# A change to a kernel

A Trainium2 kernel in raw Bass. Each change is traced through the code before it is run; then its result is given, and at the end why.

## The inputs

From the reference program:

~~~python
kernel_name = 'mk_gnn_preln_d2_gnn_r8_4cfd62'
~~~

The reference program's inputs, by name, type and shape:

~~~text
x: float32 [6250, 128]
src: int32 [200000]
dst: int32 [200000]
edge_attr_64: float32 [200000, 64]
edge_weight: float32 [200000]
L0_gnn_We1: float32 [64, 128]
L0_gnn_be1: float32 [128]
L0_gnn_We2: float32 [128, 128]
L0_gnn_be2: float32 [128]
L0_gnn_Wt: float32 [1, 128]
L0_gnn_bt: float32 [128]
L0_gnn_Wn1: float32 [256, 128]
L0_gnn_bn1: float32 [128]
L0_gnn_Wn2: float32 [128, 128]
L0_gnn_bn2: float32 [128]
L1_gnn_W1: float32 [128, 128]
L1_gnn_b1: float32 [128]
L1_gnn_W2: float32 [128, 128]
L1_gnn_b2: float32 [128]
~~~

## The kernel

This version passes the check below. Parts that the changes do not touch are left out, as marked.

~~~python
from contextlib import ExitStack
import concourse.bass as bass
from concourse import mybir
F32 = mybir.dt.float32
F32R = mybir.dt.float32r
BF16 = mybir.dt.bfloat16
F16 = mybir.dt.float16
I32 = mybir.dt.int32
ALU = mybir.AluOpType
ACT = mybir.ActivationFunctionType
AX = mybir.AxisListType
P = 128
D = 128
K_EDGE = 64
N_NODES = 6250
N_EDGES = 200000
EPS = 1e-5
NT = -(-N_NODES // P)
GT = 7
NG = NT // GT
N_PAD = NT * P
assert NG * GT == NT
TB = 4
BLK = TB * P
RING = 4
NPAIR = -(-N_EDGES // (2 * BLK * RING)) * RING
NBODY = NPAIR // RING
NB = 2 * NPAIR
NTILE = NB * TB
E_PAD = NTILE * P
W_LOG2 = 6
W = 1 << W_LOG2
ACC = N_PAD + W
NBP = 98
NBJ = NB // NBP
# ... lines 36 to 39 left out
assert TAIL in (0, 32, 64, 96)
CW = 10
# ... lines 42 to 45 left out
NCB = 28
NWIN = CB * NCB
C_NODES = NWIN * CW
# ... lines 49 to 53 left out
NP3 = 3
ZK = NP3 * NP3
def gnn_program(nc, x, ea, ew, src, src_tiles, dst_tiles, dst_blocks, We1, be1, We2, be2, Wt, bt, Wn1, bn1, Wn2, bn2,
                W1, b1, W2, b2, out):
    ctx = ExitStack()
    with ctx:
        def sb(name, shape, dt=F32):
            return ctx.enter_context(nc.sbuf_tensor(name, shape, dt))
        def sem(name):
            return ctx.enter_context(nc.semaphore(name))
# ... lines 64 to 73 left out
        xs = sb("xs", [P, NT, D])
        nodes = sb("nodes", [P, NT, D])
        acc = sb("acc", [P, 2, ACC])
        stats = sb("stats", [P, NT, 6])
# ... lines 78 to 80 left out
        rstd = sb("rstd", [P, NT])
        shift = sb("shift", [P, NT])
        count_n = sb("count_n", [P, NT])
        we1 = sb("we1", [P, D])
        we2 = sb("we2", [P, D])
        wn1a = sb("wn1a", [P, D])
        wn1b = sb("wn1b", [P, D])
        wn2 = sb("wn2", [P, D])
        w1 = sb("w1", [P, D])
        w2 = sb("w2", [P, D])
        cols = sb("cols", [P, 4])
        be1_c, be2_c, bt_c, b1_c = (cols[:, i:i + 1] for i in range(4))
        bn1_r = sb("bn1_r", [P, D])
        bn2_r = sb("bn2_r", [P, D])
        b2_r = sb("b2_r", [P, D])
        wt_f = sb("wt_f", [ZK, D])
        wt_p = sb("wt_p", [ZK, NP3, D], BF16)
        wt9 = sb("wt9", [ZK, D], BF16)
        ones = sb("ones", [P, P], F32R)
        iota_s = sb("iota_s", [P, W])
        EC = E_PAD // P
# ... lines 102 to 106 left out
        ew_f, ew_p, ea_s, ew_s, hid = (arena[:, a:b] for a, b in zip(cuts, cuts[1:]))
        ew_p = ew_p.bitcast(BF16).rearrange("p (i c) -> p i c", i=NP3)
# ... lines 109 to 125 left out
        base_all = sb("base_all", [P, NB], I32)
        base_now = sb("base_now", [1, NB], I32)
        great_all = sb("great_all", [P, NB], I32)
        params = sb("params", [1, 4], I32)
        blk_up = sb("blk_up", [1, NB])
# ... lines 131 to 140 left out
        rel = sb("rel", [P, NTILE])
        idx = sb("idx", [P, RING, 2 * TB], I32)
        RROW = RING * 2 * TB * D
        big = sb("big", [P, RROW * NP3 // 2])
        assert RROW * NP3 // 2 == RROW + 2 * TB * D + 2 * BLK
        rows = big[:, 0:RROW].rearrange("p (u q t d) -> p u q t d", u=RING, q=2, t=TB)
        msg_flat = big[:, RROW:RROW + 2 * TB * D]
        msg = msg_flat.rearrange("p (q t d) -> p q t d", q=2, t=TB)
        tw = big[:, RROW + 2 * TB * D:RROW + 2 * TB * D + 2 * BLK].rearrange("p (q c) -> p q c", q=2)
        rows1 = big[:, :].bitcast(BF16).rearrange("p (u q t i d) -> p u q t i d", u=RING, q=2, t=TB, i=NP3)
# ... lines 151 to 165 stand in the diff
        ps = ctx.enter_context(nc.psum_tensor("ps", [P, 8 * BANK], F32))
        p_hid = [ps[:, q * BANK:(q + 1) * BANK] for q in (0, 1)]
        p_z = ps[:, 2 * BANK:3 * BANK]
        p_ef = [ps[:, q * BANK:(q + 1) * BANK] for q in (3, 4)]
        p_pre = [ps[:, q * BANK:(q + 1) * BANK] for q in (5, 6)]
        p_agg = ps[:, 7 * BANK:7 * BANK + 4 * W].rearrange("p (q s w) -> p q s w", q=2, s=2)
        p_iota = ps[:, 7 * BANK + 4 * W:7 * BANK + 5 * W]
# ... lines 173 to 180 stand in the diff
        dst_loaded = sem("dst_loaded")
        ew_loaded = sem("ew_loaded")
        consts_made = sem("consts_made")
        base_made = sem("base_made")
        base_stored = sem("base_stored")
        base_loaded = sem("base_loaded")
        sweeps_made = sem("sweeps_made")
# ... lines 188 to 193 stand in the diff
        stats_made = sem("stats_made")
        normed = sem("normed")
        turned = sem("turned")
        stage2_made = sem("stage2_made")
        prod_made = sem("prod_made")
        nodes_made = sem("nodes_made")
        xh_made = sem("xh_made")
# ... lines 201 to 222 left out
        x1_chain = sem("x1_chain")
        x1_stats = sem("x1_stats")
        out_chain = sem("out_chain")
        counts_moved = sem("counts_moved")
        acc_staged = sem("acc_staged")
        upd_mm = sem("upd_mm")
        x1_made = sem("x1_made")
        normed1 = sem("normed1")
        staged1 = sem("staged1")
        turned1 = sem("turned1")
        acc1_made = sem("acc1_made")
# ... lines 234 to 239 left out
        tile_up_made = sem("tile_up_made")
# ... lines 241 to 256 left out
        hid2_mm = sem("hid2_mm")
        hid2_made = sem("hid2_made")
        out_mm = sem("out_mm")
        out_made = sem("out_made")
        out_stored = sem("out_stored")
        N_PARAMS = 16
# ... lines 263 to 271 left out
        def group(ap, g):
            return ap[:, bass.ds(g * GT, GT)]
        def acc_group(g, which=0):
            v = acc[:, which, 0:N_PAD].rearrange("f (p t) -> f t p", t=NT)
            return v[:, bass.ds(g * GT, GT), :]
        @block.sync
        def _(sp):
# ... lines 279 to 285 left out
            for to, of in ((wn1a, Wn1[0:D, :]), (wn1b, Wn1[D:2 * D, :]), (we2, We2), (wn2, Wn2), (w1, W1), (w2, W2)):
                sp.dma_start(to[:, :], of).then_inc(params_loaded, 16)
            for q in (0, 1):
                sp.dma_start(we1[q * K_EDGE:(q + 1) * K_EDGE, :], We1).then_inc(params_loaded, 16)
            with nc.allow_non_contiguous_dma(reason="four bias columns"):
                for i, b in enumerate((be1, be2, bt, b1)):
                    sp.dma_start(cols[:, i:i + 1], b.rearrange("(p a) -> p a", a=1)).then_inc(params_loaded, 16)
            for to, b in ((bn1_r, bn1), (bn2_r, bn2), (b2_r, b2)):
                sp.dma_start(to[:, :], b.rearrange("(a d) -> a d", a=1).to_broadcast([P, D])).then_inc(params_loaded, 16)
            sp.dma_start(wt_f[:, :], Wt.to_broadcast([ZK, D])).then_inc(params_loaded, 16)
            sp.dma_start(ew_f, ew).then_inc(ew_loaded, 16)
            sp.wait_ge(base_made, 2)
            sp.dma_start(base_d.rearrange("(p j) -> p j", j=NBJ), least[:, :]).then_inc(base_stored, 16)
            sp.dma_start(great_d.rearrange("(p j) -> p j", j=NBJ), great[:, :]).then_inc(base_stored, 16)
# ... lines 300 to 306 left out
            sp.dma_start(great_all[:, :], great_one.to_broadcast([P, NB])).then_inc(base_loaded, 16)
            sp.dma_start(base_all[:, :], one_row.to_broadcast([P, NB])).then_inc(base_loaded, 16)
            sp.wait_ge(ew_split, 2)
            for k in range(NP3):
                for i in range(NP3):
                    sp.dma_start(ew_rows[NP3 * k + i, :].rearrange("(p c) -> p c", p=P), ew_p[:, i, :])\
                      .then_inc(ew_stored, 16)
                sp.dma_start(wt9[NP3 * k:NP3 * k + NP3, :], wt_p[NP3 * k:NP3 * k + NP3, k, :])\
# ... lines 315 to 321 stand in the diff
                sp.dma_start(to[0:NWIN, :], of.rearrange("(a n) -> a n", a=1).to_broadcast([NWIN, NTILE]))\
                  .then_inc(tile_ends_loaded, 16)
            sp.wait_ge(ew_stored, 16 * ZK)
            sp.wait_ge(sweeps_made, 1)
            sweeps, start, total, bodies = load_params(sp)
            ew_v = ew_rows.rearrange("k (n q c) -> k n q c", q=2, c=BLK)
            with sp.Fori(0, sweeps) as s:
                with sp.Fori(0, NBODY) as b:
                    for u in range(RING):
                        pair = b * RING + u
                        sp.wait_ge(slot_free, s * NPAIR + b * RING + u + 1)
                        sp.dma_start(idx[:, u, :], src[bass.ds(pair, 1), :, :].rearrange("a p t -> p (a t)"))\
                          .then_inc(idx_loaded[u], 16)
                        sp.dma_start(ea_s[:, u, :], ea[bass.ds(pair, 1), :, :].rearrange("a p c -> p (a c)"))\
# ... lines 336 to 342 left out
            sp.wait_ge(acc_added, sweeps * NB)
            sp.dma_start(src_i, src_tiles).then_inc(src_loaded, 16)
            sp.dma_start(count_n[:, :], acc[0:1, 1, 0:N_PAD].rearrange("a (p t) -> a p t", t=NT)).then_inc(counts_moved, 16)
            t1 = table1.rearrange("(p t) d -> p t d", t=NT)
            for g in range(NG):
                sp.wait_ge(parts_made, g + 1)
                sp.dma_start(t1[:, g * GT:(g + 1) * GT, :], parts[:, g % 2].rearrange("p t i d -> p t (i d)"))\
# ... lines 350 to 352 left out
            with sp.Fori(0, sweeps) as s:
                with sp.Fori(0, bodies) as b:
                    done = sp.snap(body, min_val=0, max_val=MAX_SWEEPS * NBODY)
                    for u in range(RING):
                        pair = body_at(start, b) * RING + u
                        sp.wait_ge(slot1_free, done * RING + u + 1)
                        sp.dma_start(idx[:, u, :], src[bass.ds(pair, 1), :, :].rearrange("a p t -> p (a t)"))\
                          .then_inc(idx1_loaded[u], 16)
# ... lines 361 to 367 stand in the diff
        def _(pool):
            pool.memset(ident[:, :], 0.0).then_inc(consts_made, 1)
            pool.memset(ones[:, :].bitcast(F32), 1.0).then_inc(consts_made, 1)
            pool.iota(iota_s[:, :], pattern=[[1, W]], base=0, channel_multiplier=0,
                      allow_small_or_imprecise_dtypes=True).then_inc(consts_made, 1)
            for to, pattern, base, step in ((iota_b, [[1, P]], 0, 0), (iota_k, [[1, CK]], 0, 0),
                                            (blk_up, [[1, NB]], 1, 0),
                                            (win_low, [[0, 1]], 0, CW), (win_off, [[CK, NWIN]], 0, 0)):
                pool.iota(to[:, :], pattern=pattern, base=base, channel_multiplier=step,
                          allow_small_or_imprecise_dtypes=True).then_inc(consts_made, 1)
            pool.memset(zeros[:, :], 0.0).then_inc(consts_made, 1)
# ... lines 379 to 384 stand in the diff
                with pool.Fori(0, times) as b:
                    for u in range(RING):
                        pool.wait_ge(free, b * RING + u + 1)
                        pool.wait_ge(loaded[u], b * 16 + 16)
                        pool.sem_inc(pairs_begun, 1)
                        for q in (0, 1):
                            for t in range(TB):
                                at = q * TB + t
                                pool.indirect_dma_start(
                                    to(u, q, t), None, table,
# ... lines 395 to 408 stand in the diff
        @block.scalar
        def _(act):
            def root(which):
                act.wait_ge(var_made, which)
# ... lines 413 to 426 stand in the diff
            def sigmoid(q, n):
                act.wait_ge(z_done, n)
                act.activation(tw[:, q, :], p_z, ACT.Sigmoid, bias=bt_c).then_inc(tw_made, 1)
            def hidden(q, n):
                act.wait_ge(hid_mm, n)
                act.activation(hid[:, q, :], p_hid[q], ACT.Relu, bias=be1_c).then_inc(hid_made, 1)
            def message(q, n):
                act.wait_ge(pre_made, n)
                m = msg[:, q, :, :].rearrange("p t d -> p (t d)")
                act.activation(m, m, ACT.Relu).then_inc(msg_made, 1)
# ... lines 437 to 448 left out
            act.wait_ge(params_loaded, 16 * N_PARAMS)
            for u in range(RING):
                pair_step(0, u, u == 0)
            with act.Fori(1, sweeps * NBODY) as b:
                for u in range(RING):
                    pair_step(b, u, False)
# ... lines 455 to 463 stand in the diff
                for u in range(GT):
                    t = g * GT + u
                    i = act.activation(nodes[:, t, :],
                                       xs[:, t, :], ACT.Relu,
                                       bias=shift[:, t:t + 1], scale=rstd[:, t:t + 1])
# ... lines 469 to 472 left out
                act.activation(parts[:, g % 2, :, 0, :], nodes[:, g * GT:(g + 1) * GT, :], ACT.Copy).then_inc(parts_first, 1)
            def move_windows(k, half, windows):
                for i in windows:
                    act.wait_ge(c_built, k * CB + i + 1)
                    act.activation(c_sums[half].rearrange("p a (i n) -> p i n a", i=CB)[:, i, :, :],
                                   p_c[i % 2].rearrange("p (n a) -> p n a", a=NT), ACT.Copy).then_inc(c_moved, 1)
            def move_rows(batches):
                act.wait_ge(c_done, batches + 1)
                act.activation(c_rows[:, :], p_cs, ACT.Copy).then_inc(c_staged, 1)
            move_windows(0, 0, range(CB))
            with act.Fori(0, (NCB - 2) // 2) as kk:
# ... lines 484 to 488 left out
                    move_windows(k, (1 + j) % 2, [CB - 1])
            act.wait_ge(c_done, NCB - 1)
            move_windows(NCB - 1, (NCB - 1) % 2, range(CB - 1))
# ... lines 492 to 517 stand in the diff
            def weight_product(u, q):
                pe.matmul(p_z, wt9[:, :], ew_s[:, u, q, :], start=True, stop=True).then_inc(z_done, 1)
            def hidden_product(u, q):
# ... lines 521 to 525 left out
            def message_product(q, n):
                pe.wait_ge(ef_made, n)
                for t in range(TB):
                    i = pe.matmul(p_pre[q][:, t * D:(t + 1) * D], ef[:, q, t * P:(t + 1) * P], wn1b[:, :],
                                  start=True, stop=True)
                i.then_inc(pre_mm, 1)
            def aggregate(n):
                pe.wait_ge(msg_made, n)
                pe.wait_ge(hot_made, n)
                for q in (0, 1):
                    for t in range(TB):
# ... lines 537 to 543 stand in the diff
                n = b * (2 * RING) + 2 * u
                pe.wait_ge(in_loaded[u], b * 32 + 32)
                weight_product(u, 0)
# ... lines 547 to 551 left out
                edge_product(1, n + 2)
                if not first:
                    aggregate(n)
# ... lines 555 to 580 stand in the diff
            def sum_rows(b, u):
                n = b * (2 * RING) + 2 * u
                pe.wait_ge(hot1_made, n + 2)
                for q in (0, 1):
                    pe.wait_ge(gathered1[u][q], b * (16 * TB) + 16 * TB)
                    for t in range(TB):
                        for p in range(NP3):
                            i = pe.matmul(p_agg[:, q, 0, :], rows1[:, u, q, t, p, :], hot1[:, q, t, :],
                                          start=(t == 0 and p == 0), stop=(t == TB - 1 and p == NP3 - 1))
# ... lines 590 to 592 left out
            def count_window(k, i):
                entry = pe.value_load(win_row[0:1, bass.ds(k + i * NCB, 1)], min_val=0, max_val=VISIT * (MAX_VISITS + 1) - 1)
# ... lines 595 to 617 left out
            def turn_rows(batches):
                pe.wait_ge(c_staged, batches + 1)
                pe.wait_ge(c_added, batches)
                pe.sem_inc(turns_begun, 1)
                pe.transpose(p_cst, c_rows[:, :], ident[0:CROW, 0:CROW]).then_inc(c_turned, 1)
            pe.wait_ge(win_loaded, 16)
            pe.wait_ge(normed1, NG)
# ... lines 625 to 633 left out
            with pe.Fori(0, (NCB - 2) // 2) as kk:
                for j in (0, 1):
                    batch(kk * 2 + (1 + j), (1 + j) % 2, False)
            batch(NCB - 1, (NCB - 1) % 2, False)
            for i in range(CB - 1):
                row_sums(NCB, (NCB - 1) % 2, i)
            turn_rows(NCB)
            with pe.Fori(NCB, total) as b:
# ... lines 642 to 658 stand in the diff
            def chain(instruction):
                step[0] += 1
# ... lines 661 to 667 stand in the diff
            chain(dve.tensor_reduce(tleast[:, :, :], by_tile, AX.X, ALU.min))
            chain(dve.tensor_reduce(tgreat[:, :, :], by_tile, AX.X, ALU.max))
# ... lines 670 to 686 stand in the diff
                chain(dve.tensor_tensor(half[:, :], m_even, m_odd, ALU.subtract))
                chain(dve.tensor_tensor(var[:, :], s_even, s_odd, ALU.add))
                settle()
                chain(dve.tensor_scalar(mean[:, :], mean[:, :], 0.5, None, ALU.mult))
                chain(dve.tensor_scalar(half[:, :], half[:, :], 0.5, None, ALU.mult))
                settle()
                chain(dve.tensor_tensor(half[:, :], half[:, :], half[:, :], ALU.mult))
                settle()
                chain(dve.scalar_tensor_tensor(out=var[:, :], in0=var[:, :], scalar=1.0 / D, in1=half[:, :],
                                               op0=ALU.mult, op1=ALU.add))
                settle()
                dve.tensor_scalar(var[:, :], var[:, :], EPS, None, ALU.add).then_inc(var_made, 1)
                dve.wait_ge(root_made, which)
                chain(dve.reciprocal(rstd[:, :], var[:, :]))
                settle()
                dve.scalar_tensor_tensor(out=shift[:, :], in0=mean[:, :], scalar=-1.0, in1=rstd[:, :],
                                         op0=ALU.mult, op1=ALU.mult).then_inc(stats_made, 1)
            for g in range(NG):
                dve.wait_ge(x_loaded[g], 16)
                for t in range(g * GT, (g + 1) * GT):
                    i = dve.bn_stats(stats[:, t, :], xs[:, t, :])
# ... lines 708 to 725 stand in the diff
            settle()
            chain(dve.tensor_tensor(cand_row, cand_row, blk_up[0:1, :], ALU.add))
            chain(dve.tensor_reduce(params[:, 0:1], span_row, AX.X, ALU.max))
            settle()
            chain(dve.tensor_scalar(cand_row, cand_row, 1.0, None, ALU.subtract))
            chain(dve.tensor_scalar(params[:, 0:1], params[:, 0:1], W_LOG2, None, ALU.logical_shift_right))
            settle()
            chain(dve.tensor_reduce(params[:, 1:2], cand_row, AX.X, ALU.min))
            chain(dve.tensor_scalar(params[:, 0:1], params[:, 0:1], 1, None, ALU.add))
            settle()
            chain(dve.tensor_scalar(params[:, 1:2], params[:, 1:2], 3, None, ALU.logical_shift_right))
            settle()
            chain(dve.tensor_scalar(params[:, 1:2], params[:, 1:2], NBODY - NCB - 1, None, ALU.min))
            settle()
# ... lines 740 to 745 stand in the diff
            def first_windows():
                chain(dve.tensor_copy(base_now[:, :], base_all[0:1, :]))
                chain(dve.tensor_tensor(rel[:, :].rearrange("p (n t) -> p n t", t=TB),
                                        dst_t[:, :].rearrange("p (n t) -> p n t", t=TB),
                                        base_all[:, :].rearrange("p (n a) -> p n a", a=1).to_broadcast([P, NB, TB]),
                                        ALU.subtract))
                settle()
                chain(dve.memset(rel[:, FULL_TILES + (TAIL > 0):NTILE], -float(2 * N_PAD)))
                if TAIL:
                    chain(dve.memset(rel[TAIL:P, FULL_TILES:FULL_TILES + 1], -float(2 * N_PAD)))
                settle()
            def next_windows(done, n):
                dve.tensor_scalar(rel[:, :], rel[:, :], float(W), None, ALU.subtract).then_inc(done, 1)
                dve.tensor_scalar(base_now[:, :], base_now[:, :], W, N_PAD, ALU.add, ALU.min).then_inc(done, 1)
                dve.wait_ge(done, n * 2 + 2)
                dve.sem_inc(windows_moved, 1)
            iota_t = p_iota.rearrange("p (a w) -> p a w", a=1).to_broadcast([P, TB, W])
            def one_hot(to, b, u, q):
                at = b * (RING * 2 * TB) + (2 * u + q) * TB
                r = rel[:, bass.ds(at, TB)].rearrange("p (t a) -> p t a", a=1).to_broadcast([P, TB, W])
# ... lines 766 to 771 stand in the diff
            dve.wait_ge(tile_up_made, 1)
            chain(dve.tensor_copy(low, win_low[w, :]))
            chain(dve.tensor_scalar(high, win_low[w, :], float(CW - 1), None, ALU.add))
            settle()
            chain(dve.tensor_scalar(meets[w, :], tleast_all[w, :], high, None, ALU.is_le))
            settle()
            chain(dve.scalar_tensor_tensor(out=meets[w, :], in0=tgreat_all[w, :], scalar=low, in1=meets[w, :],
                                           op0=ALU.is_ge, op1=ALU.mult))
            settle()
            chain(dve.scalar_tensor_tensor(out=firsts[w, :], in0=tile_up[w, :], scalar=-float(NTILE + 1), in1=meets[w, :],
                                           op0=ALU.add, op1=ALU.mult))
            settle()
            chain(dve.tensor_reduce(first, firsts[w, :], AX.X, ALU.min))
# ... lines 785 to 801 left out
            dve.tensor_tensor(win_i[w, :], n, first, ALU.add).then_inc(win_made, 1)
            def window_base(blk):
                return dve.value_load(base_now[0:1, bass.ds(blk, 1)], min_val=0, max_val=N_PAD)
            def add_sums(total, blk, pairs):
                starts = [window_base(blk + q) for q in (0, 1)]
                dve.wait_ge(agg_mm, pairs)
                for q, at in enumerate(starts):
                    to = acc[:, :, bass.ds(at, W)]
                    dve.wait_ge(acc_added, total + q)
                    dve.tensor_tensor(to, p_agg[:, q, :, :], to, ALU.add).then_inc(acc_added, 1)
            def pair_step(s, b, u, first):
                total = s * NB + b * (2 * RING) + 2 * u
                for q in (0, 1):
                    dve.wait_ge(ef_mm, total + q + 1)
                    dve.wait_ge(tw_made, total + q + 1)
                    dve.scalar_tensor_tensor(out=ef[:, q, :], in0=p_ef[q], scalar=be2_c, in1=tw[:, q, :],
                                             op0=ALU.add, op1=ALU.mult).then_inc(ef_made, 1)
                if not first:
                    add_sums(total - 2, b * (2 * RING) + 2 * u - 2, s * NPAIR + b * RING + u)
                for q in (0, 1):
                    one_hot(hot, b, u, q).then_inc(hot_made, 1)
                for q in (0, 1):
                    dve.wait_ge(pre_mm, total + q + 1)
                    dve.wait_ge(gathered[u][q], (s * NBODY + b) * (16 * TB) + 16 * TB)
                    dve.tensor_tensor(msg[:, q, :, :].rearrange("p t d -> p (t d)"), p_pre[q],
                                      rows[:, u, q, :, :].rearrange("p t d -> p (t d)"), ALU.add)\
                       .then_inc(pre_made, 1)
                dve.wait_ge(pre_made, total + 2)
                dve.sem_inc(slot_free, 1)
            with dve.Fori(0, sweeps) as s:
                for u in range(RING):
                    pair_step(s, 0, u, u == 0)
                with dve.Fori(1, NBODY) as b:
                    for u in range(RING):
                        pair_step(s, b, u, False)
# ... lines 837 to 862 stand in the diff
                    dve.wait_ge(parts_made, g)
                dve.tensor_tensor(left, nodes[:, g * GT:(g + 1) * GT, :], parts[:, g % 2, :, 0, :], ALU.subtract)\
                   .then_inc(parts_chain, 1)
                dve.wait_ge(parts_chain, 2 * g + 1)
                dve.tensor_copy(parts[:, g % 2, :, 1, :], left).then_inc(parts_chain, 1)
                dve.wait_ge(parts_chain, 2 * g + 2)
# ... lines 869 to 877 stand in the diff
                dve.wait_ge(slot1_free, pairs + RING)
                for q, at in enumerate(starts):
                    to = acc[:, 0, bass.ds(at, W)]
                    dve.wait_ge(acc1_added, total + q)
                    dve.tensor_tensor(to, p_agg[:, q, 0, :], to, ALU.add).then_inc(acc1_added, 1)
# ... lines 883 to 888 left out
            chain(dve.tensor_scalar(src_b, src_i, 1.0 / NT, 0.5 / NT - 0.5, ALU.mult, ALU.add))
            settle()
# ... lines 891 to 931 left out
            dve.sem_inc(c_hot_free, 2)
            dve.sem_inc(c_moved, 2)
            dve.sem_inc(c_added, 1)
            acc_c = acc[:, 0, 0:C_NODES].rearrange("p (i k n) -> p k i n", k=NCB, n=CW)
            def add_rows(batches):
                dve.wait_ge(c_turned, batches)
                to = acc_c[:, bass.ds(batches - 1, 1), :, :].rearrange("p a i n -> p (a i) n")
                dve.tensor_tensor(to, p_cst.rearrange("p (i n) -> p i n", i=CB), to, ALU.add).then_inc(c_added, 1)
# ... lines 940 to 951 left out
            dve.wait_ge(acc1_added, NCB * (2 * RING))
            add_rows(NCB)
            with dve.Fori(NCB, bodies) as b:
                for u in range(RING):
                    pair_hots(body_at(start, b), u)
                    pair_sums(b, body_at(start, b), u, NCB + 1)
            with dve.If(sweeps > 1):
                body = dve.alloc_register("body")
                dve.reg_mov(body, bodies)
                with dve.Fori(1, sweeps) as s:
                    done = dve.snap(body, min_val=0, max_val=MAX_SWEEPS * NBODY)
                    dve.wait_ge(acc1_added, done * (2 * RING))
                    next_windows(rel1_made, s - 1)
                    with dve.Fori(0, bodies) as b:
                        done = dve.snap(body, min_val=0, max_val=MAX_SWEEPS * NBODY)
                        for u in range(RING):
# ... lines 968 to 982 stand in the diff
    from concourse.bass_utils import run_bass_kernel_spmd
    x, src, dst, ea, ew = (np.asarray(a) for a in (x, src, dst, edge_attr_64, edge_weight))
    extra = E_PAD - N_EDGES
# ... lines 986 to 988 left out
    arrays = {
        "x": np.pad(x, ((0, N_PAD - N_NODES), (0, 0))).reshape(P, NT * D),
        "ea": ea.reshape(NPAIR, 2, BLK, K_EDGE).transpose(0, 1, 3, 2).reshape(NPAIR, P, BLK),
        "ew": np.pad(ew, (0, extra)).reshape(P, E_PAD // P),
        "src": src.reshape(NPAIR, 2 * TB, P).transpose(0, 2, 1),
        "src_tiles": src.reshape(NTILE, P).T,
        "dst_tiles": dst.reshape(NTILE, P).T,
# ... lines 996 to 1010 left out
~~~

## The check

Each version is built for the chip and then run in the instruction-level simulator with its race detector on. The run must end, and the outputs must be finite and agree with the reference within bounds. A version can fail by a data race, a semaphore race, a deadlock, NaN or inf, wrong values, a read of memory that it has not written, or a refusal by the build. The simulator fills memory that was never written with NaN and refuses most reads of bytes that still belong to an earlier tile. The race detector takes semaphore waits and drains, with what follows from them, as order. Queue order serves between TensorE's matmuls and transposes, except in the row-tile case below; on another engine it does not order a compute instruction's write after an earlier compute instruction's read, whatever the distance. It also counts as data races, when nothing orders them, two engines on one PSUM bank and 32-partition quadrant, reads included; two matmuls from different row tiles of one tiling mode into one bank and quadrant; and two Pool instructions in which different Q7 cores both read or both write the same 16 partitions, the cores being counted from each operand's start partition. A wait on an engine's compute instruction covers its earlier compute instructions. Most reads of SBUF or PSUM bytes last written under another tensor's name are refused, padding included.

## Change 1, to the kernel above

~~~diff
--- before.py
+++ after.py
@@ -151,15 +151,19 @@
         parts = big[:, 0:2 * GT * D * NP3 // 2].bitcast(BF16).rearrange("p (s t i d) -> p s t i d", s=2, t=GT, i=NP3)
         left = big[:, GT * D * NP3:GT * D * NP3 + GT * D].rearrange("p (t d) -> p t d", t=GT)
         ef = sb("ef", [P, 2, BLK])
-        stage, stage2 = (a.rearrange("p q c -> p (q c)")[:, 0:GT * D].rearrange("p (t d) -> p t d", t=GT)
-                         for a in (tw, ef[:, :, :]))
+        half_at = RROW + 2 * TB * D - GT * D
+        stages, stages2 = ([a[:, 0:GT * D].rearrange("p (t d) -> p t d", t=GT) for a in pair] for pair in (
+            (big[:, RROW + 2 * TB * D:], big[:, half_at:]),
+            (ef[:, :, :].rearrange("p q c -> p (q c)"), big[:, half_at - GT * D:])))
+        assert NBJ * BLK + 2 * NB <= half_at - GT * D and GT * D * (NP3 + 1) <= RROW + 2 * TB * D
         dst_b = big[0:NBP, 0:NBJ * BLK].bitcast(I32).rearrange("p (j c) -> p j c", j=NBJ)
-        cand_row, span_row = msg_flat[0:1, 0:NB], msg_flat[0:1, NB:2 * NB].bitcast(I32)
+        cand_row, span_row = big[0:1, NBJ * BLK:NBJ * BLK + NB], big[0:1, NBJ * BLK + NB:NBJ * BLK + 2 * NB].bitcast(I32)
         nodes_flat = nodes[:, :, :].rearrange("p t d -> p (t d)")
         tleast_all, tgreat_all = (nodes_flat[:, i * NTILE:(i + 1) * NTILE].bitcast(I32) for i in (0, 1))
-        meets, tile_up = (nodes_flat[:, i * NTILE:(i + 1) * NTILE] for i in (2, 3))
+        meets = nodes_flat[:, 2 * NTILE:3 * NTILE]
+        tile_up = ew_f
         firsts = nodes_flat[:, 0:NTILE]
-        assert 4 * NTILE <= NT * D
+        assert 3 * NTILE <= NT * D and NTILE == EC
         hot = sb("hot", [P, 2, TB, W], F32R)
         hot1 = sb("hot1", [P, 2, TB, W], BF16)
         BANK = 512
@@ -173,8 +177,8 @@
         p_c = [ps[:, q * BANK:q * BANK + CK] for q in (0, 1)]
         p_cs = ps[0:CROW, 2 * BANK:2 * BANK + D]
         p_cst = ps[:, 3 * BANK:3 * BANK + CROW]
-        p_turn = ps[:, 0:GT * D].rearrange("p (t d) -> p t d", t=GT)
-        p_prod = ps[:, 2 * BANK:2 * BANK + GT * D].rearrange("p (t d) -> p t d", t=GT)
+        p_turn, p_prod = ([ps[:, q * BANK:q * BANK + GT * D].rearrange("p (t d) -> p t d", t=GT) for q in pair]
+                          for pair in ((0, 4), (2, 6)))
         ident = sb("ident", [P, P])
         x_loaded = [sem(f"x_loaded{g}") for g in range(NG)]
         params_loaded = sem("params_loaded")
@@ -188,6 +192,7 @@
         ew_split = sem("ew_split")
         ew_stored = sem("ew_stored")
         wt_placed = sem("wt_placed")
+        pool_chain = sem("pool_chain")
         dve_chain = sem("dve_chain")
         var_made = sem("var_made")
         root_made = sem("root_made")
@@ -315,7 +320,7 @@
                   .then_inc(wt_placed, 16)
             t0 = table0.rearrange("(p t) d -> p t d", t=NT)
             with sp.Fori(0, NG) as g:
-                sp.wait_ge(nodes_made, g + 2)
+                sp.wait_ge(nodes_made, g + 1)
                 sp.dma_start(t0[:, bass.ds(g * GT, GT), :], nodes[:, bass.ds(g * GT, GT), :]).then_inc(table0_stored, 16)
             sp.wait_ge(table0_stored, 16 * NG)
             for to, of in ((tleast_all, tleast_d), (tgreat_all, tgreat_d)):
@@ -361,7 +366,7 @@
                     sp.reg_add(body, body, 1)
             ov = out.rearrange("p (t d) -> p t d", d=D)
             with sp.Fori(0, NG) as g:
-                sp.wait_ge(out_made, g + 2)
+                sp.wait_ge(out_made, g + 1)
                 sp.dma_start(ov[:, bass.ds(g * GT, GT), :], xs[:, bass.ds(g * GT, GT), :]).then_inc(out_stored, 16)
             sp.wait_ge(out_stored, 16 * NG)
         @block.gpsimd
@@ -379,6 +384,22 @@
             pool.wait_ge(consts_made, 9)
             pool.affine_select(out=ident[:, :], in_=ident[:, :], compare_op=ALU.not_equal, fill=1.0,
                                base=0, pattern=[[-1, P]], channel_multiplier=1).then_inc(consts_made, 1)
+            pool.wait_ge(ew_loaded, 16)
+            pool.wait_ge(params_loaded, 16 * N_PARAMS)
+            n = 0
+            for whole, pieces in ((ew_f, ew_p), (wt_f[:, :], wt_p[:, :, :])):
+                for i in range(NP3):
+                    last = pool.tensor_copy(pieces[:, i, :], whole)
+                    if i < NP3 - 1:
+                        last.then_inc(pool_chain, 1)
+                        pool.wait_ge(pool_chain, n + 1)
+                        pool.tensor_tensor(whole, whole, pieces[:, i, :], ALU.subtract).then_inc(pool_chain, 1)
+                        pool.wait_ge(pool_chain, n + 2)
+                        n += 2
+                last.then_inc(ew_split, 1)
+            pool.wait_ge(ew_split, 2)
+            pool.iota(tile_up, pattern=[[1, NTILE]], base=1, channel_multiplier=0,
+                      allow_small_or_imprecise_dtypes=True).then_inc(tile_up_made, 1)
             pool.wait_ge(sweeps_made, 1)
             sweeps, start, total, bodies = load_params(pool)
             def gathers(table, to, loaded, free, landed, times):
@@ -395,14 +416,12 @@
                                     bass.IndirectOffsetOnAxis(ap=idx[:, u, at:at + 1], axis=0))\
                                     .then_inc(landed[u][q], 16)
             pool.wait_ge(table0_stored, 16 * NG)
-            pool.iota(tile_up, pattern=[[1, NTILE]], base=1, channel_multiplier=0,
-                      allow_small_or_imprecise_dtypes=True).then_inc(tile_up_made, 1)
             gathers(table0, lambda u, q, t: rows[:, u, q, t, :], idx_loaded, slot_free, gathered, sweeps * NBODY)
             for g in range(NG):
                 pool.wait_ge(normed1, g + 1)
-                if g:
-                    pool.wait_ge(turned1, g)
-                pool.tensor_copy(stage2, nodes[:, g * GT:(g + 1) * GT, :]).then_inc(staged1, 1)
+                if g >= 2:
+                    pool.wait_ge(turned1, g - 1)
+                pool.tensor_copy((stages2[0], stages[0])[g % 2], nodes[:, g * GT:(g + 1) * GT, :]).then_inc(staged1, 1)
             for s in (0, 1):
                 pool.wait_ge(table1_stored[s], 16 * ((NG + 1 - s) // 2))
             gathers(table1, lambda u, q, t: rows1[:, u, q, t].rearrange("p i d -> p (i d)"), idx1_loaded, slot1_free, gathered1, total)
@@ -413,14 +432,13 @@
                 act.activation(var[:, :], var[:, :], ACT.Sqrt).then_inc(root_made, 1)
             root(1)
             act.wait_ge(stats_made, 1)
-            with act.Fori(0, NG) as g:
-                for u in range(GT):
-                    if u == 0:
-                        act.wait_ge(turned, g + 1)
-                        act.wait_ge(xh_made, g + 1)
-                    t = g * GT + u
-                    i = act.activation(stage[:, u, :], xs[:, bass.ds(t, 1), :].rearrange("p a d -> p (a d)"), ACT.Relu,
-                                       bias=shift[:, bass.ds(t, 1)], scale=rstd[:, bass.ds(t, 1)])
+            for g in range(NG):
+                if g >= 2:
+                    act.wait_ge(turned, g - 1)
+                    act.wait_ge(xh_made, g - 1)
+                for t in range(g * GT, (g + 1) * GT):
+                    i = act.activation(stages[g % 2][:, t - g * GT, :], xs[:, t, :], ACT.Relu,
+                                       bias=shift[:, t:t + 1], scale=rstd[:, t:t + 1])
                 i.then_inc(normed, 1)
             act.wait_ge(sweeps_made, 1)
             sweeps, start, total, bodies = load_params(act)
@@ -455,9 +473,10 @@
             message(0, sweeps * NB)
             message(1, sweeps * NB)
             act.wait_ge(acc_added, sweeps * NB)
-            with act.Fori(0, NG) as g:
-                act.wait_ge(upd_mm, g + 1)
-                act.activation(stage, acc_group(g), ACT.Copy).then_inc(acc_staged, 1)
+            for g in range(NG):
+                if g >= 2:
+                    act.wait_ge(upd_mm, g - 1)
+                act.activation(stages[g % 2], acc_group(g), ACT.Copy).then_inc(acc_staged, 1)
             root(2)
             act.wait_ge(stats_made, 2)
             for g in range(NG):
@@ -492,26 +511,31 @@
             move_rows(NCB - 1)
             move_windows(NCB - 1, (NCB - 1) % 2, [CB - 1])
             move_rows(NCB)
-            with act.Fori(0, NG) as g:
+            for g in range(NG):
                 act.wait_ge(hid2_mm, g + 1)
-                act.wait_ge(out_mm, g + 1)
-                act.activation(stage, p_turn, ACT.Relu, bias=b1_c).then_inc(hid2_made, 1)
+                if g >= 2:
+                    act.wait_ge(out_mm, g - 1)
+                act.activation(stages[g % 2], p_turn[g % 2], ACT.Relu, bias=b1_c).then_inc(hid2_made, 1)
         @block.tensor
         def _(pe):
             pe.wait_ge(consts_made, 10)
             pe.wait_ge(params_loaded, 16 * N_PARAMS)
-            pe.sem_inc(turned, 1)
-            with pe.Fori(0, NG) as g:
-                pe.wait_ge(normed, g + 1)
-                pe.wait_ge(stage2_made, g + 1)
-                for u in range(GT):
-                    i = pe.transpose(p_turn[:, u, :], stage[:, u, :], ident[:, :])
-                i.then_inc(turned, 1)
-                pe.wait_ge(stage2_made, g + 2)
-                pe.wait_ge(nodes_made, g + 1)
-                for u in range(GT):
-                    i = pe.matmul(p_prod[:, u, :], stage2[:, u, :], wn1a[:, :], start=True, stop=True)
-                i.then_inc(prod_made, 1)
+            for g in range(NG + 1):
+                if g < NG:
+                    pe.wait_ge(normed, g + 1)
+                    if g >= 2:
+                        pe.wait_ge(stage2_made, g - 1)
+                    for u in range(GT):
+                        i = pe.transpose(p_turn[g % 2][:, u, :], stages[g % 2][:, u, :], ident[:, :])
+                    i.then_inc(turned, 1)
+                m = g - 1
+                if m >= 0:
+                    pe.wait_ge(stage2_made, m + 1)
+                    if m >= 2:
+                        pe.wait_ge(nodes_made, m - 1)
+                    for u in range(GT):
+                        i = pe.matmul(p_prod[m % 2][:, u, :], stages2[m % 2][:, u, :], wn1a[:, :], start=True, stop=True)
+                    i.then_inc(prod_made, 1)
             pe.wait_ge(sweeps_made, 1)
             sweeps, start, total, bodies = load_params(pe)
             hot_f = hot[:, :, :, :].bitcast(F32)
@@ -537,7 +561,7 @@
                         pe.matmul(p_agg[:, q, 0, :], msg[:, q, t, :], hot_f[:, q, t, :],
                                   start=(t == 0), stop=(t == TB - 1))
                     for t in range(TB):
-                        i = pe.matmul(p_agg[:, q, 1, :], ones[:, :], hot[:, q, t, :],
+                        i = pe.matmul(p_agg[0:1, q, 1, :], ones[:, 0:1], hot[:, q, t, :],
                                       start=(t == 0), stop=(t == TB - 1))
                 i.then_inc(agg_mm, 1)
             def pair_step(b, u, first):
@@ -555,26 +579,28 @@
                 message_product(0, n + 1)
                 message_product(1, n + 2)
             pe.wait_ge(wt_placed, 16 * NP3)
-            pe.wait_ge(nodes_made, NG + 1)
+            pe.wait_ge(nodes_made, NG)
             for u in range(RING):
                 pair_step(0, u, u == 0)
             with pe.Fori(1, sweeps * NBODY) as b:
                 for u in range(RING):
                     pair_step(b, u, False)
             aggregate(sweeps * NB)
-            pe.sem_inc(upd_mm, 1)
-            with pe.Fori(0, NG) as g:
+            for g in range(NG):
                 pe.wait_ge(acc_staged, g + 1)
-                pe.wait_ge(x1_made, g + 1)
+                if g >= 2:
+                    pe.wait_ge(x1_made, g - 1)
                 for u in range(GT):
-                    i = pe.matmul(p_prod[:, u, :], stage[:, u, :], wn2[:, :], start=True, stop=True)
+                    i = pe.matmul(p_prod[g % 2][:, u, :], stages[g % 2][:, u, :], wn2[:, :], start=True, stop=True)
                 i.then_inc(upd_mm, 1)
-            with pe.Fori(0, NG) as g:
+            for g in range(NG):
                 pe.wait_ge(staged1, g + 1)
-                pe.wait_ge(acc1_made, g + 1)
+                if g >= 2:
+                    pe.wait_ge(acc1_made, g - 1)
                 for u in range(GT):
-                    i = pe.transpose(p_turn[:, u, :], stage2[:, u, :], ident[:, :])
+                    i = pe.transpose(p_turn[g % 2][:, u, :], (stages2[0], stages[0])[g % 2][:, u, :], ident[:, :])
                 i.then_inc(turned1, 1)
+            pe.wait_ge(acc1_made, NG)
             pe.sem_inc(slot1_free, RING)
             pe.sem_inc(c_done, 1)
             pe.sem_inc(c_staged, 1)
@@ -642,17 +668,22 @@
                 for u in range(RING):
                     sum_rows(b, u)
             pe.wait_ge(acc1_added, total * (2 * RING))
-            pe.sem_inc(out_mm, 1)
-            with pe.Fori(0, NG) as g:
-                h = acc_group(g)
-                pe.wait_ge(hid2_made, g + 1)
-                pe.matmul(p_turn[:, 0:4, :], w1[:, :], h[:, 0:4, :], start=True, stop=True)
-                pe.matmul(p_turn[:, 4:GT, :], w1[:, :], h[:, 4:GT, :], start=True, stop=True).then_inc(hid2_mm, 1)
-                pe.wait_ge(hid2_made, g + 2)
-                pe.wait_ge(out_made, g + 1)
-                for u in range(GT):
-                    i = pe.matmul(p_prod[:, u, :], stage[:, u, :], w2[:, :], start=True, stop=True)
-                i.then_inc(out_mm, 1)
+            for g in range(NG + 1):
+                if g < NG:
+                    h = acc_group(g)
+                    if g >= 2:
+                        pe.wait_ge(hid2_made, g - 1)
+                    pe.matmul(p_turn[g % 2][:, 0:4, :], w1[:, :], h[:, 0:4, :], start=True, stop=True)
+                    pe.matmul(p_turn[g % 2][:, 4:GT, :], w1[:, :], h[:, 4:GT, :], start=True, stop=True)\
+                      .then_inc(hid2_mm, 1)
+                m = g - 1
+                if m >= 0:
+                    pe.wait_ge(hid2_made, m + 1)
+                    if m >= 2:
+                        pe.wait_ge(out_made, m - 1)
+                    for u in range(GT):
+                        i = pe.matmul(p_prod[m % 2][:, u, :], stages[m % 2][:, u, :], w2[:, :], start=True, stop=True)
+                    i.then_inc(out_mm, 1)
         @block.vector
         def _(dve):
             step = [0]
@@ -661,7 +692,6 @@
                 return instruction.then_inc(dve_chain, 1)
             def settle():
                 dve.wait_ge(dve_chain, step[0])
-            chain(dve.memset(acc[:, :, :], 0.0))
             chain(dve.memset(stats[:, :, :], 0.0))
             dve.wait_ge(dst_loaded, 32)
             by_tile = dst_b.rearrange("p j (t c) -> p j t c", t=TB)
@@ -670,17 +700,6 @@
             settle()
             chain(dve.tensor_reduce(least[:, :], tleast[:, :, :], AX.X, ALU.min))
             dve.tensor_reduce(great[:, :], tgreat[:, :, :], AX.X, ALU.max).then_inc(base_made, 2)
-            dve.wait_ge(ew_loaded, 16)
-            dve.wait_ge(params_loaded, 16 * N_PARAMS)
-            for whole, pieces in ((ew_f, ew_p), (wt_f[:, :], wt_p[:, :, :])):
-                for i in range(NP3):
-                    last = dve.tensor_copy(pieces[:, i, :], whole)
-                    if i < NP3 - 1:
-                        chain(last)
-                        settle()
-                        chain(dve.tensor_tensor(whole, whole, pieces[:, i, :], ALU.subtract))
-                        settle()
-                last.then_inc(ew_split, 1)
             def layer_norm_scales(which):
                 m_even, s_even, m_odd, s_odd = (stats[:, :, i] for i in (1, 2, 4, 5))
                 chain(dve.tensor_tensor(mean[:, :], m_even, m_odd, ALU.add))
@@ -708,18 +727,6 @@
             chain(i)
             settle()
             layer_norm_scales(1)
-            dve.sem_inc(stage2_made, 1)
-            dve.sem_inc(nodes_made, 1)
-            dve.sem_inc(xh_made, 1)
-            dve.wait_ge(params_loaded, 16 * N_PARAMS)
-            bn1_g = bn1_r[:, :].rearrange("p (a d) -> p a d", a=1).to_broadcast([P, GT, D])
-            with dve.Fori(0, NG) as g:
-                dve.wait_ge(normed, g + 1)
-                dve.tensor_tensor(group(xs, g), group(xs, g), stage, ALU.add).then_inc(xh_made, 1)
-                dve.wait_ge(turned, g + 2)
-                dve.tensor_copy(stage2, p_turn).then_inc(stage2_made, 1)
-                dve.wait_ge(prod_made, g + 1)
-                dve.tensor_tensor(group(nodes, g), p_prod, bn1_g, ALU.add).then_inc(nodes_made, 1)
             dve.wait_ge(base_loaded, 32)
             chain(dve.tensor_tensor(span_row, great_all[0:1, :], base_all[0:1, :], ALU.subtract))
             chain(dve.tensor_scalar(cand_row, great_all[0:1, :], float(C_NODES), 1024.0, ALU.is_lt, ALU.mult))
@@ -740,6 +747,22 @@
             chain(dve.tensor_scalar(params[:, 3:4], params[:, 1:2], -1, NBODY, ALU.mult, ALU.add))
             settle()
             dve.tensor_tensor(params[:, 2:3], params[:, 3:4], params[:, 0:1], ALU.mult).then_inc(sweeps_made, 1)
+            dve.wait_ge(params_loaded, 16 * N_PARAMS)
+            bn1_g = bn1_r[:, :].rearrange("p (a d) -> p a d", a=1).to_broadcast([P, GT, D])
+            for g in range(NG + 1):
+                if g < NG:
+                    x_g = xs[:, g * GT:(g + 1) * GT, :]
+                    dve.wait_ge(normed, g + 1)
+                    dve.tensor_tensor(x_g, x_g, stages[g % 2], ALU.add).then_inc(xh_made, 1)
+                    dve.wait_ge(turned, g + 1)
+                    if g >= 2:
+                        dve.wait_ge(prod_made, g - 1)
+                    dve.tensor_copy(stages2[g % 2], p_turn[g % 2]).then_inc(stage2_made, 1)
+                m = g - 1
+                if m >= 0:
+                    dve.wait_ge(prod_made, m + 1)
+                    dve.tensor_tensor(nodes[:, m * GT:(m + 1) * GT, :], p_prod[m % 2], bn1_g, ALU.add)\
+                       .then_inc(nodes_made, 1)
             dve.wait_ge(sweeps_made, 1)
             sweeps, start, total, bodies = load_params(dve)
             chain(dve.tensor_copy(p_iota, iota_s[:, :]))
@@ -766,6 +789,8 @@
                 return dve.tensor_tensor(to[:, q, :, :], iota_t, r, ALU.is_equal)
             first_windows()
             dve.sem_inc(slot_free, RING)
+            chain(dve.memset(acc[:, :, :], 0.0))
+            chain(dve.memset(p_agg, 0.0))
             w = slice(0, NWIN)
             low, high, first, last, n = (win_n[w, i:i + 1] for i in range(5))
             dve.wait_ge(tile_ends_loaded, 32)
@@ -837,26 +862,26 @@
                 add_sums(s * NB + NB - 2, NB - 2, s * NPAIR + NPAIR)
                 dve.wait_ge(acc_added, s * NB + NB)
                 next_windows(rel_made, s)
-            dve.sem_inc(x1_made, 1)
             dve.wait_ge(counts_moved, 16)
-            bn2_g = bn2_r[:, :].rearrange("p (a d) -> p a d", a=1).to_broadcast([P, GT, D])
-            with dve.Fori(0, NG) as g:
-                c = count_n[:, bass.ds(g * GT, GT)].rearrange("p (t a) -> p t a", a=1).to_broadcast([P, GT, D])
-                dve.tensor_tensor(stage2, bn2_g, c, ALU.mult).then_inc(x1_chain, 1)
-                dve.wait_ge(x1_chain, g * 2 + 1)
-                dve.tensor_tensor(group(xs, g), group(xs, g), stage2, ALU.add).then_inc(x1_chain, 1)
-                dve.wait_ge(upd_mm, g + 2)
-                dve.wait_ge(x1_chain, g * 2 + 2)
-                dve.tensor_tensor(group(xs, g), group(xs, g), p_prod, ALU.add).then_inc(x1_made, 1)
-                dve.wait_ge(x1_made, g + 2)
-                for u in range(GT):
-                    t = g * GT + u
-                    i = dve.bn_stats(stats[:, bass.ds(t, 1), :].rearrange("p a s -> p (a s)"),
-                                     xs[:, bass.ds(t, 1), :].rearrange("p a d -> p (a d)"))
+            def add_bias(g):
+                for t in range(g * GT, (g + 1) * GT):
+                    i = dve.scalar_tensor_tensor(out=xs[:, t, :], in0=bn2_r[:, :], scalar=count_n[:, t:t + 1],
+                                                 in1=xs[:, t, :], op0=ALU.mult, op1=ALU.add)
+                i.then_inc(x1_chain, 1)
+            add_bias(0)
+            for g in range(NG):
+                x_g = xs[:, g * GT:(g + 1) * GT, :]
+                dve.wait_ge(upd_mm, g + 1)
+                dve.wait_ge(x1_chain, g + 1)
+                dve.tensor_tensor(x_g, x_g, p_prod[g % 2], ALU.add).then_inc(x1_made, 1)
+                if g < NG - 1:
+                    add_bias(g + 1)
+                dve.wait_ge(x1_made, g + 1)
+                for t in range(g * GT, (g + 1) * GT):
+                    i = dve.bn_stats(stats[:, t, :], xs[:, t, :])
                 i.then_inc(x1_stats, 1)
             dve.wait_ge(x1_stats, NG)
             layer_norm_scales(2)
-            dve.sem_inc(acc1_made, 1)
             for g in range(NG):
                 dve.wait_ge(parts_first, g + 1)
                 if g:
@@ -869,9 +894,11 @@
                 dve.tensor_tensor(parts[:, g % 2, :, 2, :], left, parts[:, g % 2, :, 1, :], ALU.subtract)\
                    .then_inc(parts_made, 1)
                 dve.wait_ge(turned1, g + 1)
-                dve.tensor_copy(acc_group(g), p_turn).then_inc(acc1_made, 1)
+                dve.tensor_copy(acc_group(g), p_turn[g % 2]).then_inc(acc1_made, 1)
             first_windows()
-            dve.wait_ge(acc1_made, NG + 1)
+            chain(dve.tensor_copy(p_iota, iota_s[:, :]))
+            settle()
+            dve.wait_ge(acc1_made, NG)
             def add_sums1(batches, total, blk, pairs):
                 starts = [window_base(blk + q) for q in (0, 1)]
                 dve.wait_ge(c_added, batches)
@@ -968,15 +995,14 @@
                             pair_hots(body_at(start, b), u)
                             pair_sums(done, body_at(start, b), u, NCB + 1)
                         dve.reg_add(body, body, 1)
-            dve.sem_inc(hid2_made, 1)
-            dve.sem_inc(out_made, 1)
             b2_g = b2_r[:, :].rearrange("p (a d) -> p a d", a=1).to_broadcast([P, GT, D])
-            with dve.Fori(0, NG) as g:
-                dve.wait_ge(out_mm, g + 2)
-                dve.tensor_tensor(stage2, p_prod, b2_g, ALU.add).then_inc(out_chain, 1)
+            for g in range(NG):
+                x_g, y = xs[:, g * GT:(g + 1) * GT, :], stages2[g % 2]
+                dve.wait_ge(out_mm, g + 1)
+                dve.tensor_tensor(y, p_prod[g % 2], b2_g, ALU.add).then_inc(out_chain, 1)
                 dve.wait_ge(out_chain, g + 1)
-                dve.scalar_tensor_tensor(out=group(xs, g), in0=stage2, scalar=0.0, in1=group(xs, g),
-                                         op0=ALU.max, op1=ALU.add).then_inc(out_made, 1)
+                dve.scalar_tensor_tensor(out=x_g, in0=y, scalar=0.0, in1=x_g, op0=ALU.max, op1=ALU.add)\
+                   .then_inc(out_made, 1)
 def kernel(x, src, dst, edge_attr_64, edge_weight, **w):
     import numpy as np
     import concourse.bacc as bacc
~~~

### Trace

1. Hunks in order.
- 151: `stages` = big[5120:6016] and big[4224:5120]; `stages2` = ef[0:896] and big[3328:4224]; `cand_row`/`span_row` to big[2048:2832]; `tile_up` becomes `ew_f`.
- 173: `p_turn` on banks 0-1 and 4-5, `p_prod` on banks 2-3 and 6-7.
- 188: new semaphore `pool_chain`.
- 315, 361: SP waits drop from g + 2 to g + 1.
- 379, 395: Pool takes the bf16 splits and the earlier `tile_up` iota; the staged1 copies alternate between two buffers.
- 413, 455, 492: ACT loops unrolled, two buffers.
- 492-642: PE loops unrolled, the first and the last also skewed; the count matmul writes `p_agg[0:1, q, 1, :]`.
- 661-708: DVE loses the early acc memset, the split and the stage loop.
- 740: the stage loop returns after the parameter arithmetic.
- 766: memsets of acc and `p_agg`.
- 837-968: x1, acc1 and output loops; `p_iota` is copied again.

2. Sizes. NT = 49, NG = 7, GT*D = 896, RROW = 4096, big = 6144 columns. half_at = 5120 - 896 = 4224. The asserts hold: 2048 + 784 = 2832 <= 3328, and 3584 <= 5120. NTILE = 1568 = EC. `left` (2688:3584) overlaps `stages2[1]` (3328:4224), but the staged1 phase uses `(stages2[0], stages[0])`, so the two are never live together.

3. First pipeline. At g=0 ACT fills stages[0] and normed becomes 1; PE transposes into banks 0-1, turned 1; DVE copies to ef, stage2_made 1. At g=1 PE transposes into banks 4-5, then product 0 waits stage2_made 1. At g=2 ACT waits turned 1 and xh_made 1, PE waits stage2_made 1, and DVE waits prod_made 1 before rewriting ef. Product m=2 waits nodes_made 1. At g=7 only product 6 and nodes 6 remain. No cycle arises, and each reuse has its wait two groups back. SP's `nodes_made, g + 1` matches a count that now starts at 0.

4. Does sigmoid overwrite stages[0] (tw) before DVE has read it? ACT waits z_done, and PE issues pair_step only after `pe.wait_ge(nodes_made, NG)`, which follows the DVE reads. The gathers into rows wait on slot_free, increased by DVE after the same loop. Ordered.

5. Pool split. Each subtraction, and each copy but the last of each array, is followed by a `pool_chain` wait: 1, 2, 3, 4 for ew, then 5 to 8 for wt. `pool.wait_ge(ew_split, 2)` precedes the iota over ew_f. The operands lie in SBUF and start at partition 0, so each Q7 core keeps its own partitions. DVE reads tile_up after tile_up_made.

6. Bank 7. p_prod[1] covers its columns 0-383, over p_agg and p_iota. Phase 1 finishes before `tensor_copy(p_iota, iota_s)`. The upd phase clobbers p_iota again; the added copy plus `settle()` restores it before hot1 needs it. The output phase needs it no longer.

7. The count matmul writes partition 0 only, while add_sums reads all 128 partitions of `p_agg[:, q, :, :]`. `chain(dve.memset(p_agg, 0.0))` supplies the rest; the Trainium skill's PSUM page says that inactive partitions keep their data, so they stay 0. PE's first aggregate waits hot_made, which comes later on DVE. Counts are taken from `acc[0:1, 1, ...]`, which is intact. The acc memset is covered by the settles of the window arithmetic.

8. What did the moved DVE blocks carry? The removed or moved waits are ew_loaded, params_loaded, normed, turned and prod_made. Before the change, `dve.wait_ge(turned, g + 2)` came before the parameter arithmetic. At g=0 that meant a PE transpose, and PE had passed `pe.wait_ge(consts_made, 10)`. So DVE inherited Pool's constants from it.

9. Now the arithmetic `chain(dve.tensor_tensor(cand_row, cand_row, blk_up[0:1, :], ALU.add))` runs before the first `dve.wait_ge(turned, g + 1)`. blk_up is written by `pool.iota(to[:, :], ...)` with consts_made. What orders DVE behind it? The DVE waits met first are dst_loaded 32, x_loaded[g] 16, dve_chain, root_made 1 and base_loaded 32. root_made comes from ACT, whose root waits only var_made, a DVE increment. base_loaded comes from SP DMAs after `base_made, 2`, again from DVE. The ew_split wait on SP comes after the base_all DMA, so it does not serve either. No printed line connects Pool's iota with this read.

10. Lines 279-285 and 300-306 of SP are left out, and a consts_made wait there would carry the order. The printed lines give no such wait. By time the iota probably lands long before the read, so the value would be right, but the detector counts only waits and drains. This is a Pool write to SBUF against a DVE read with no wait between them.

11. iota_s is read after the stage loop, where turned again covers consts_made. Only blk_up is consumed ahead of it, as the other operands of that block come from DMA or DVE.

12. The x1 phase. add_bias(0) gives x1_chain 1; x1 group 0 waits upd_mm 1 and x1_chain 1. PE at g=2 waits x1_made 1, and ACT waits upd_mm 1 before refilling. At g=6 DVE's waits are 7. No cycle.

13. The acc1 phase. Pool at g=2 waits turned1 1, PE at g=2 waits acc1_made 1. `pe.wait_ge(acc1_made, NG)` precedes the slot1_free increments, so rows1 cannot overwrite stages[0] early.

14. Output phase: DVE writes stages2[0] at g=2 after its own read at g=0. It waits out_mm 3, and PE's product 2 waited out_made 1, which covers that read. The ef, p_turn and p_prod reuses close likewise.

15. Weighing: the pipelines and bank reuse hold. The blk_up read has lost its transitive order on every schedule that the printed lines allow, and it comes early. The forecast is a data race on blk_up, with doubt left only by the SP lines not printed.

Verdict before the run: it fails with a data race (chance of passing: 21 in 100).

### Result

The version failed with a data race.

~~~text
RaceCondition: Single-core race (core 0)
READ(blk_up) without proper synchronization with prior op WRITE(blk_up) which is Pool instruction #11, but this READ is only synchronized with Pool instructions through #4.
Prior Instruction I-361 :  PL Iota out=[dt.float32@blk_up_set:[[392, 1], [1, 392]]] pattern=[[1, 392]] base=1 channel_multiplier=0  update:S[consts_made]++1
Current Instruction I-3387 : DVE TensorTensor wait:S[dve_chain]>=15 out=[dt.float32@big_set+2048:[[6144, 1], [1, 392]]] in=[dt.float32@big_set+2048:[[6144, 1], [1, 392]], dt.float32@blk_up_set:[[392, 1], [1, 392]]] op=AluOpType.add  update:S[dve_chain]++1
~~~

## Trying a fix

Steps 8 to 11 already found this fault. The message's READ of `blk_up`, I-3387, waits only for `dve_chain` 15; I-361, Pool's #11, is its iota, and DVE is ordered only through #4. A `consts_made` wait before the read restores what `turned` had carried.

~~~diff
--- before.py
+++ after.py
@@ -732,4 +732,5 @@
             chain(dve.tensor_scalar(cand_row, great_all[0:1, :], float(C_NODES), 1024.0, ALU.is_lt, ALU.mult))
             settle()
+            dve.wait_ge(consts_made, 10)
             chain(dve.tensor_tensor(cand_row, cand_row, blk_up[0:1, :], ALU.add))
             chain(dve.tensor_reduce(params[:, 0:1], span_row, AX.X, ALU.max))
~~~

The printed Pool lines raise `consts_made` ten times, the last by the `affine_select`, so a wait for 10 covers the iota of `blk_up` and every later DVE read of a constant. Those ten need nothing from DVE, so no deadlock arises. The risk is a second fault behind the first: the one-column count matmul, the Pool split, or a left-out alias of the moved buffers. The printed waits for these hold, so passing is likelier than not. Chance of passing: 77 in 100.

The patched version failed with a data race.

~~~text
RaceCondition: Single-core race (core 0)
WRITE(ps) without proper synchronization with prior op READ(ps) which is DVE instruction #96, but this WRITE is only synchronized with DVE instructions through #95.
Prior Instruction I-3449 : DVE TensorTensor wait:S[prod_made]>=6 out=[dt.float32@nodes_set+4480:[[6272, 128], [1, 896]]] in=[dt.float32@ps_set+3072:[[4096, 128], [1, 896]], dt.float32@bn1_r_set:[[128, 128], [0, 7], [1, 128]]] op=AluOpType.add  update:S[nodes_made]++1
Current Instruction I-3489 : DVE TensorCopy out=[dt.float32@ps_set+3840:[[4096, 128], [1, 64]]] in=[dt.float32@iota_s_set:[[64, 128], [1, 64]]]  update:S[dve_chain]++1
~~~

### A second try, on top of the first

The run shows that the first fault is gone and that another one, which it hid, now shows. READ I-3449, DVE #96, adds bias to p_prod[1], columns 3072 to 3967 of ps, for m = 5. WRITE I-3489 copies iota_s into p_iota, columns 3840 to 3903, and DVE is ordered only through #95. The reworked `p_turn, p_prod` line puts p_prod[1] on banks 6 and 7, over p_iota. The stage loop's last waits do not cover the m = 5 read's completion, and DVE queue order does not order a compute instruction's write after an earlier compute instruction's read. Step 6 relied on that order. The repair can supply a wait for `nodes_made` before the copy; NG covers every group and also the later memset of p_agg. The second copy already follows `x1_made` NG.

~~~diff
--- before.py
+++ after.py
@@ -767,4 +767,5 @@
             dve.wait_ge(sweeps_made, 1)
             sweeps, start, total, bodies = load_params(dve)
+            dve.wait_ge(nodes_made, NG)
             chain(dve.tensor_copy(p_iota, iota_s[:, :]))
             def first_windows():
~~~

The seven nodes additions each raise `nodes_made` by one and all stand earlier in DVE's queue, so the wait for 7 ends and orders the copy into p_iota and the memset of p_agg after every read of p_prod[1]. PE needs nothing that this delays in a cycle. The later reuses traced on DVE have waits two groups back. What remains is a fault after this point, such as the one-column count product or a left-out alias. Chance of passing: 77 in 100.

The patched version passed the check.

The patched version passed, so the two waits close both reported races; it was not run on a chip. The patch cures them. `nodes_made, NG` also waits for group 6, one group more than the reported read at m = 5 needs, and holds the `p_iota` copy until then. The change's double buffers stay.

## Why change 1 failed

The rule that decides both faults is the check's: off TensorE, only waits, drains and what follows from them count as order. Before the change, the stage loop ran ahead of the `blk_up` read. At g=0 its `dve.wait_ge(turned, g + 2)` required a transpose that PE issues only after `pe.wait_ge(consts_made, 10)`, so DVE inherited the order behind Pool's constants.

For the second fault the rule is that, on an engine other than TensorE, queue order does not order a compute instruction's write after an earlier compute instruction's read, whatever the distance. Before the change `p_prod` stood on banks 2 and 3 only, so `p_iota` in bank 7 shared no bytes with it.

The Trainium skill's overview says engines synchronise only through semaphores, so the `blk_up` hazard exists on a chip. Pool's iota waits for nothing in the printed code while DVE first goes through DMA round trips, so stale data is unlikely; no chip run shows either.

The trace in hindsight. The forecast was right. Steps 8 and 9 decided it, by listing the waits that left with the moved loop. Step 10 rested on left-out SP lines; the message settles that doubt, since the order reached only Pool #4.

Step 6 is false: "Phase 1 finishes before `tensor_copy(p_iota, iota_s)`". DVE reads `p_prod[1]` last at m=5, which raises `nodes_made` to 6. The last link back, product 6, waited for `nodes_made` 5 and for `stage2_made` 7, whose copy stands just before that read in DVE's queue, so the order stops one instruction short. `sweeps_made` was incremented earlier. The first try's run reported this race, and the patched version, with `dve.wait_ge(nodes_made, NG)` ahead of the copy, passed.

Step 15 repeats it with "bank reuse hold"; this reuse does not.

To carry over. When a block is moved below other work on its engine, list the waits it carried and the order they brought from third engines, then check each read that now comes first. Where banks or other buffers are reused under a new name, also look for a wait that covers the last read of the old contents, the writing engine's own included unless it is TensorE.
